# A change to a kernel

A Trainium2 kernel in raw Bass for eight cores. Each change is traced through the code before it is run; then its result is given, and at the end why.

## The inputs

From the reference program:

~~~python
kernel_name = 'mk_conv_seq_d1_conv_nchw256_4ce75c'
_drawn_inputs = setup_inputs
def setup_inputs(seed: int = 0):
    np.random.seed(seed)
    _w = jnp.asarray
    def _rec_inputs():
        import jax
        import jax.numpy as jnp
        _gk = jax.random.key(seed)
        x = -0.0002928 + 1 * jax.random.normal(jax.random.fold_in(_gk, 1), (4, 256, 64, 64), jnp.float32)
        return x
    x = _rec_inputs()
    def _L0_conv_setup():
        import jax, jax.numpy as jnp
        import numpy as np
        EPS = 1e-05
        key = jax.random.key(seed)
        ks = jax.random.split(key, 6)
        B, C, H, W = (4, 256, 64, 64)
        Cr = C // 4
        return {'x': jax.random.normal(ks[0], (B, C, H, W), dtype=jnp.float32), 'gamma': jax.random.normal(ks[1], (1,), dtype=jnp.float32), 'w1': jax.random.normal(ks[2], (Cr, C), dtype=jnp.float32) * 0.05, 'b1': jax.random.normal(ks[3], (Cr,), dtype=jnp.float32) * 0.05, 'w2': jax.random.normal(ks[4], (C, Cr), dtype=jnp.float32) * 0.05, 'b2': jax.random.normal(ks[5], (C,), dtype=jnp.float32) * 0.05}
    _L0_conv_all = _L0_conv_setup()
    _L0_conv_in = {k: v for k, v in _L0_conv_all.items() if k in ('gamma', 'w1', 'b1', 'w2', 'b2', )}
    del _L0_conv_all
    return {
        "x": x,
        "L0_conv_gamma": _L0_conv_in["gamma"],
        "L0_conv_w1": _L0_conv_in["w1"],
        "L0_conv_b1": _L0_conv_in["b1"],
        "L0_conv_w2": _L0_conv_in["w2"],
        "L0_conv_b2": _L0_conv_in["b2"],
    }
def setup_inputs(seed=0):
    import zlib
    import numpy as np
    out = dict(_drawn_inputs(seed))
    spreads = {}
    factors = {'L0_conv_w1': 3.122}
    for name, (base, spread) in spreads.items():
        noise = np.random.default_rng([zlib.crc32(name.encode()), seed]).standard_normal(out[name].shape)
        drawn = base * np.exp(spread * noise) if base else spread * noise
        out[name] = jnp.asarray(drawn.astype(out[name].dtype))
    for name, factor in factors.items():
        out[name] = (out[name] * factor).astype(out[name].dtype)
    return out
~~~

## The kernel

This version passes the check below. Parts that the changes do not touch are left out, as marked.

~~~python
import math
from collections import namedtuple
from contextlib import ExitStack
import numpy as np
import concourse.bass as bass
from concourse import mybir
F32 = mybir.dt.float32
F16 = mybir.dt.float16
I32 = mybir.dt.int32
ALU = mybir.AluOpType
ACT = mybir.ActivationFunctionType
AX = mybir.AxisListType
CORES = 8
P = 128
BLK = 512
TPB = BLK // P
RING = 4
# ... lines 18 to 21 left out
EPS = 1e-5
# ... lines 23 to 27 left out
Tile = namedtuple("Tile", "k kind row blk t v acc first last o kept taken pair bank before")
GROUP = 2
PAIR_TILES = 2
def block_order(NB):
    QB = NB // 2
    columns = [b for i in range(QB) for b in (i, QB + i)]
    return [columns[1], columns[0]] + columns[2:]
def tile_order(NB, NT, CH, slots):
    QB, QT = NB // 2, NT // 2
    tiles, accs = [], []
# ... lines 38 to 42 left out
    def add(kind, row, blk, t, pv=False, first=False, last=False, kept=(), taken=(), pair=None):
        nonlocal v, o
        other = kind == "other"
        k = len(tiles)
        bank = k % RING if own0 is None else (k - own0) % (RING - 1)
        tiles.append(Tile(k, kind, row, blk, t, v if pv else None, len(accs) if pv else None, first, last,
                          o if other else None, kept, taken, pair, bank, holds.get(bank)))
        holds[bank] = tiles[-1]
# ... lines 51 to 53 left out
    for g in range((NT - QT) // GROUP):
        for blk in columns if g else block_order(NB):
            inside = [c for c in range((blk - QB) * TPB, (blk - QB + 1) * TPB) if c >= 0]
            for t in range(GROUP):
                taken = tuple((c, unit[c, g]) for c in inside if c < g * GROUP)
                later = sorted({c // PAIR_TILES for c in inside if c >= (g + 1) * GROUP})
                kept = list(zip(later, sorted(free.pop() for _ in later)))
                unit.update({(g * GROUP + t, pair): slot for pair, slot in kept})
                add("other", QT + g * GROUP + t, blk, t, blk < QB, t == 0, t == GROUP - 1, kept=tuple(kept), taken=taken)
            if blk < QB:
                accs.append(blk)
            for c in inside:
                if c < g * GROUP:
# ... lines 67 to 72 left out
    for p in range(len(pairs) + 1):
        if p < len(pairs):
            i, j = pairs[p]
            for t in range(TPB):
                add("direct", i * TPB + t, j, t, True, t == 0, t == TPB - 1, pair=p)
            accs.append(j)
        if p >= 1:
            i, j = pairs[p - 1]
            for t in range(TPB):
                add("flip", j * TPB + t, i, t, True, t == 0, t == TPB - 1, pair=p - 1)
            accs.append(i)
    own0 = len(tiles)
    for i in range(QB):
        for t in range(TPB):
            add("direct", i * TPB + t, i, t, True, t == 0, t == TPB - 1)
        accs.append(i)
    return tiles, accs
def attention_gate_kernel(nc, xt, xq, gamma, w1t, b1, w2t, b2, out):
    NB, _, _, C = xt.shape
    N = NB * BLK
    NT = N // P
    QB, QT = NB // 2, NT // 2
    NQ = N // 2
    R = w1t.shape[1]
    CH = C // P
    assert CH == 2 and NB == 8 and GROUP == 2
    KEEP_SLOTS = 32
    KEEP_COLS = PAIR_TILES * P
    tiles, accs = tile_order(NB, NT, CH, KEEP_SLOTS)
    prepared = block_order(NB)
    place = {b: idx for idx, b in enumerate(prepared)}
    TILES = len(tiles)
    by_v = [tile for tile in tiles if tile.v is not None]
    others = [tile for tile in tiles if tile.o is not None]
    ends = {tile.k: tile for tile in by_v if tile.last}
    keeping = {tile.k: n for n, tile in enumerate(tile for tile in tiles if tile.kept)}
    OTHERS = len(others)
    PER_GROUP = GROUP * NB
# ... lines 111 to 115 left out
    BY_ACT = 3
# ... lines 117 to 120 left out
    for tile in by_v:
        if tile.v >= len(by_v) - Z_LATE:
            continue
        z_copy[tile.v] = tile.t % Z_COPIES
        z_prior[tile.v] = newest.get((tile.blk, z_copy[tile.v]))
        newest[tile.blk, z_copy[tile.v]] = tile.v
    def column(row):
        return place[row // TPB] * TPB + row % TPB
    with ExitStack() as ctx:
        def sb(name, shape, dt):
            return ctx.enter_context(nc.sbuf_tensor(name, shape, dt))
        def sem(name):
            return ctx.enter_context(nc.semaphore(name))
        xh = sb("xh", [P, NT, CH, P], F16)
        xl = sb("xl", [P, NT, CH, P], F16)
        xTh = sb("xTh", [P, NT, C], F16)
        xTl = sb("xTl", [P, NT, C], F16)
        store = sb("store", [P, EXP_SLOTS, BLK], F32)
        x_in = store[:, 0:NB * TPB * C // BLK, :].rearrange("p s n -> p (s n)").rearrange("p (i t c) -> p i t c", i=NB, t=TPB)
# ... lines 140 to 144 left out
        s_wide = weight[:, 0:QB * BLK // 2].bitcast(F16).rearrange("p (i t j) -> p i t j", i=QB, t=TPB)
        found = cacc[:].rearrange("p k n -> p (k n)").bitcast(F16).rearrange("p (t k j) -> p t k j", t=NT, k=CH)
        zsum = sb("zsum", [P, Z_COPIES, NQ], F32)
        shift = sb("shift", [P, NQ], F16)
        TURN_SLOTS = 3
        keep = sb("keep", [P, KEEP_SLOTS, KEEP_COLS], F32)
        xTn = keep[:, 0:TURN_SLOTS * TPB * C // KEEP_COLS, :].rearrange("p s n -> p (s n)").rearrange(
            "p (u t c) -> p u t c", u=TURN_SLOTS, t=TPB)
# ... lines 153 to 160 left out
        identh = sb("identh", [P, P], F16)
# ... lines 162 to 165 left out
        stats = sb("stats", [P, NT, 6], F32)
        mv = sb("mv", [P, NT, 2], F32)
        ve = sb("ve", [P, NT], F32)
        half = sb("half", [P, NT], F32)
        r0 = sb("r0", [P, NT], F32)
        r1 = sb("r1", [P, NT], F32)
        r2 = sb("r2", [P, NT], F32)
        r3 = sb("r3", [P, NT], F32)
        rs = sb("rs", [P, NT], F32)
        offset = sb("offset", [P, BY_ACT * TPB], F32)
        negm = sb("negm", [P, TPB], F32)
        d1 = sb("d1", [P, NT], F32)
        scol = sb("scol", [P, NT], F32)
        nbias = sb("nbias", [P, NT], F32)
        vmin = sb("vmin", [P, 1], F32)
        low = sb("low", [1, 1], F32)
        flag = sb("flag", [1, 1], I32)
        smax = sb("smax", [P, NB], F32)
        srow = sb("srow", [P, NT], F32)
        z_part = sb("z_part", [P, 2, GROUP, NB], F32)
        z_row = sb("z_row", [P, 2, GROUP], F32)
        rz_row = sb("rz_row", [P, 2, GROUP], F32)
# ... lines 188 to 190 left out
        w_pair = sb("w_pair", [P, NT, 2], F16)
# ... lines 192 to 209 left out
        ps = ctx.enter_context(nc.psum_tensor("ps", [P, 8, BLK], F32))
        ACC = RING
        SIDE = RING - 1
        SUM_BANK, MIN_BANK = 7, 6
        W_COL, H_COL, Z_COL = TPB, TPB + NT, TPB + NT + 1
        def side_bank(i):
            return SIDE if i < QB - 1 else 1
        def acc_bank(n):
            return ACC + CH * (n % 2)
        passed = sem("passed")
        x_ld = [sem(f"x_ld{i}") for i in range(NB)]
        par_in = sem("par_in")
        consts = sem("consts")
        par_done = sem("par_done")
        st_done = sem("st_done")
# ... lines 225 to 244 stand in the diff
        turned_ps = sem("turned_ps")
        wide_ps = sem("wide_ps")
        shift_across = [sem(f"shift_across{i}") for i in range(1, QB)]
        shift_done = sem("shift_done")
# ... lines 249 to 252 left out
        mx_s = sem("mx_s")
        mx_done = sem("mx_done")
        mx_chain = sem("mx_chain")
# ... lines 256 to 260 left out
        mx_free = sem("mx_free")
# ... lines 262 to 293 left out
        z_ps = sem("z_ps")
        ez_done = sem("ez_done")
        y_ld = [sem(f"y_ld{j}") for j in range(QB)]
        y_done = sem("y_done")
# ... lines 298 to 305 stand in the diff
            i = tile.o // GROUP + BY_ACT
# ... lines 307 to 314 stand in the diff
            return z_added[v % E_SLOTS], 16 * (v // E_SLOTS + 1)
        def wait_apart(eng, *waits):
            for s, value in waits:
                eng.wait_ge(s, value)
            eng.sem_inc(passed, 1)
        z_wide = e_ring[:, by_v[-1].v % E_SLOTS, :]
        def copies_by(tile):
            if tile.pair is not None:
                return len(keeping) + tile.pair * TPB + tile.t + 1
            return len(keeping) + PAIRS * TPB + tile.blk * (TPB - 1) + min(tile.t + 1, TPB - 1)
        def cols(blk):
            return slice(blk * BLK, (blk + 1) * BLK)
        def channels(x, k, row, n):
            return x[:, row:row + n, k, :]
        def wide(frm):
            return frm.rearrange("p (t j) -> p t j", j=P)
        @block.sync
        def _(sp):
            for i, b in enumerate(prepared):
                sp.dma_start(x_in[:, i], xt[b]).then_inc(x_ld[i], 16)
            sp.dma_start(w1T[:], w1t.rearrange("(k p) r -> p k r", p=P)).then_inc(par_in, 16)
            sp.dma_start(w2T[:], w2t).then_inc(par_in, 16)
            sp.dma_start(b1c[:], b1.rearrange("(r a) -> r a", a=1)).then_inc(par_in, 16)
# ... lines 338 to 353 stand in the diff
            for j in range(QB):
                sp.dma_start(y[:, j], xq[j]).then_inc(y_ld[j], 16)
            for j in range(QB):
                for k in range(CH):
                    wait_apart(sp, (y_done, j * CH + k + 1))
                    sp.dma_start(out[j][:, k], y[:, j, k]).then_inc(y_out, 16)
            sp.wait_ge(y_out, 16 * CH * QB)
        @block.gpsimd
        def _(pool):
            nc.gpsimd.memset(identf[:], 0.0).then_inc(consts, 1)
            nc.gpsimd.memset(half[:], -0.5).then_inc(consts, 1)
            nc.gpsimd.memset(ones[:], 1.0).then_inc(consts, 1)
            nc.gpsimd.memset(ones16[:], 1.0).then_inc(consts, 1)
            nc.gpsimd.memset(zones[:], float(2.0 ** -Z_DOWN)).then_inc(consts, 1)
            nc.gpsimd.memset(zones16[:], float(2.0 ** -Z_DOWN)).then_inc(consts, 1)
# ... lines 369 to 400 stand in the diff
                wait_apart(pool, (e_done, v + 1), prior)
# ... lines 402 to 414 stand in the diff
            for tile in tiles:
# ... lines 416 to 430 stand in the diff
                                                scale=rs[:, n:n + 1])
                last.then_inc(norm_act, 1)
# ... lines 433 to 445 stand in the diff
                act.wait_ge(xs_ps, 1)
# ... lines 447 to 466 stand in the diff
                pair, slot = tile.kept[0]
                n = len(tile.kept)
                a = (pair * PAIR_TILES % TPB) * P
                step = tile.kept[1][1] - slot if n > 1 else 1
                to = keep[:, slot:slot + step * (n - 1) + 1:step, :]
                frm = ps[:, tile.bank, a:a + n * KEEP_COLS].rearrange("p (s n) -> p s n", s=n)
                nc.scalar.copy(to, frm).then_inc(copy_done, 1)
            def row_exps(tile):
# ... lines 475 to 480 left out
                elif tile.o < PER_GROUP:
                    act.wait_ge(*normalised(tile.o // 2))
                if g >= 2 and tile.o % PER_GROUP == 0:
                    act.wait_ge(zrow_done, g - 1)
                n = column(tile.row)
                nc.scalar.activation(store[:, tile.o % EXP_SLOTS, :], ps[:, tile.bank, :], ACT.Exp,
                                     bias=nbias[:, n:n + 1], scale=float(2.0 ** (-2 * XS)),
                                     accum_out=z_part[:, g % 2, tile.t, tile.blk:tile.blk + 1]).then_inc(row_exp, 1)
            def keep_scores(tile):
                act.wait_ge(s_ready, tile.k + 1)
                act.wait_ge(sub_done, tile.v + 1)
                if tile.pair is not None:
                    nc.scalar.copy(s_mem[:, tile.pair % 2, tile.t, :], ps[:, tile.bank, :]).then_inc(copy_done, 1)
                elif tile.t < TPB - 1:
                    later = slice((tile.t + 1) * P, BLK)
                    nc.scalar.copy(s_mem[:, tile.blk % 2, tile.t, later], ps[:, tile.bank, later]).then_inc(copy_done, 1)
# ... lines 497 to 502 left out
                    act.wait_ge(el_done, v - E_SLOTS + 1)
                    act.wait_ge(*added(v - E_SLOTS))
                nc.scalar.activation(e_ring[:, v % E_SLOTS, :], t_ring[:, v % EXPONENTS, :], ACT.Exp).then_inc(e_done, 1)
            def high_weight(j):
# ... lines 507 to 515 stand in the diff
                    exps(tile.v)
                if tile.kind == "other":
                    row_exps(tile)
# ... lines 519 to 525 stand in the diff
                if 0 <= tile.k - (OWN0 - 2 * NB) < NB:
                    high_weight(tile.k - (OWN0 - 2 * NB))
                if tile.k == OWN0 + 2:
                    act.wait_ge(wcol_ps, 1)
                    nc.scalar.copy(w_pair[:, :, 0], ps[:, SIDE, W_COL:W_COL + NT]).then_inc(wh_done, 1)
            act.wait_ge(zb_done, QB)
            act.wait_ge(el_done, by_v[-1].v + 1)
            nc.scalar.copy(z_wide, ps[:, side_bank(QB - 1), :]).then_inc(zw_done, 1)
# ... lines 534 to 541 left out
        def _(dve):
            count = [0]
            def chained(ins):
# ... lines 545 to 551 left out
                last.then_inc(st_done, 1)
            def variances(i):
                dve.wait_ge(st_done, i + 1)
# ... lines 555 to 564 stand in the diff
                dve.wait_ge(ve_done, n + 1)
                chained(nc.vector.tensor_tensor(r1[:, s], r0[:, s], r0[:, s], ALU.mult))
                chained(nc.vector.tensor_tensor(r2[:, s], r1[:, s], ve[:, s], ALU.mult))
                chained(nc.vector.tensor_scalar(r3[:, s], r2[:, s], -0.5 * 2 ** XS, 1.5 * 2 ** XS, ALU.mult, ALU.add))
                chained(nc.vector.tensor_tensor(rs[:, s], r3[:, s], r0[:, s], ALU.mult))
            def tokens(to, i):
                for t in range(TPB):
                    n = i * TPB + t
                    last = nc.vector.tensor_scalar(to[:, t, :], x_in[:, i, t, :], mv[:, n, 0:1], rs[:, n:n + 1],
# ... lines 574 to 602 stand in the diff
            chained(nc.vector.reciprocal(d1[:], ve[:]))
            nc.vector.tensor_scalar(nbias[:], d1[:], C * EPS, ES * math.log(2.0) - C, ALU.mult, ALU.add)
            nc.vector.tensor_scalar(scol[:], d1[:], -C * EPS, C - ES * math.log(2.0), ALU.mult, ALU.add)
            dve.wait_ge(vminT, 1)
            nc.vector.tensor_reduce(low[:], ps[0:1, MIN_BANK, 0:P], AX.X, ALU.min).then_inc(fchain, 1)
            dve.wait_ge(fchain, 1)
            nc.vector.tensor_scalar(flag[:], low[:], VAR_SAFE, None, ALU.is_lt).then_inc(flag_done, 1)
            wait_apart(dve, (flag_done, 1))
            search = dve.alloc_register("search_dve")
# ... lines 612 to 624 stand in the diff
                        dve.wait_ge(mx_turn, i)
                        dve.wait_ge(mx_xh, i)
                    tokens(searched, i).then_inc(mx_norm, 1)
# ... lines 628 to 653 stand in the diff
                nc.vector.tensor_copy(s_wide[:, i], scol[:, n:n + TPB].unsqueeze(2).broadcast_to([P, TPB, P])
                                      ).then_inc(wide_done, 1)
            def sub(tile):
                dve.wait_ge(s_ready, tile.k + 1)
                if tile.o is not None and tile.o < PER_GROUP and tile.t == 0:
                    dve.wait_ge(*((shift_across[tile.blk - 1], 16) if tile.blk else (shift_done, 1)))
                if tile.v >= EXPONENTS:
                    dve.wait_ge(e_done, tile.v - EXPONENTS + 1)
                nc.vector.scalar_tensor_tensor(t_ring[:, tile.v % EXPONENTS, :], ps[:, tile.bank, :], float(2.0 ** (-2 * XS)),
                                               shift[:, cols(tile.blk)], ALU.mult, ALU.subtract).then_inc(sub_done, 1)
            def low_part(v):
# ... lines 665 to 667 left out
                nc.vector.tensor_tensor(el_ring[:, v % RING, :], e_ring[:, v % E_SLOTS, :], eh_ring[:, v % RING, :],
                                        ALU.subtract).then_inc(el_done, 1)
            def add_context(tile):
                n, bank = tile.acc, acc_bank(tile.acc)
                dve.wait_ge(pv_done, tile.v + 1)
                to = cacc[:, :, cols(tile.blk)]
                if n < QB:
                    nc.vector.tensor_copy(to, ps[:, bank:bank + CH, :]).then_inc(acc_done, 1)
                else:
                    dve.wait_ge(acc_done, n)
                    nc.vector.tensor_tensor(to, to, ps[:, bank:bank + CH, :], ALU.add).then_inc(acc_done, 1)
            def row_sums(g):
                dve.wait_ge(row_exp, (g + 1) * PER_GROUP)
                nc.vector.tensor_reduce(z_row[:, g % 2, :], z_part[:, g % 2], AX.X, ALU.add).then_inc(zrow_done, 1)
# ... lines 682 to 684 left out
            def add_weight(tile):
                g = tile.o // PER_GROUP
                to = weight[:, cols(tile.blk)]
# ... lines 688 to 690 left out
                if g == 0 and tile.t == 0:
                    nc.vector.tensor_scalar(to, frm, rz_row[:, 0, 0:1], None, ALU.mult).then_inc(w_done, 1)
                else:
                    nc.vector.scalar_tensor_tensor(to, frm, rz_row[:, g % 2, tile.t:tile.t + 1], to, ALU.mult, ALU.add
                                                   ).then_inc(w_done, 1)
            def whole_sums(i):
                for s in range(Z_COPIES):
                    dve.wait_ge(*added(newest[i, s]))
                nc.vector.tensor_tensor(zsum[:, 0, cols(i)], zsum[:, 0, cols(i)], zsum[:, 1, cols(i)], ALU.add
                                        ).then_inc(zt_done, 1)
            def own_sums(i):
# ... lines 702 to 704 left out
                nc.vector.tensor_scalar(rz_pair[:, 0, :], rz[:], float(2.0 ** (ZS - Z_DOWN)), None, ALU.mult).then_inc(rchain, 1)
                dve.wait_ge(rchain, 3 * i + 2)
                nc.vector.scalar_tensor_tensor(rz_pair[:, 1, :], rz[:], float(2.0 ** (ZS - Z_DOWN)), rz_pair[:, 0, :],
                                               ALU.mult, ALU.subtract).then_inc(rchain, 1)
# ... lines 709 to 714 left out
            def normalise_context(i):
# ... lines 716 to 723 left out
                for k in range(CH):
                    to = cacc[:, k, cols(i)]
                    nc.vector.scalar_tensor_tensor(to, to, float(2.0 ** -(XS + ZS)), by, ALU.mult, ALU.mult,
                                                   accum_out=csum[:, k, i:i + 1]).then_inc(cn_done, 1)
            def last_context():
                dve.wait_ge(pv_done, by_v[-1].v + 1)
                for k in range(CH):
                    nc.vector.scalar_tensor_tensor(t_ring[:, k, :], ps[:, acc_bank(len(accs) - 1) + k, :], float(2.0 ** -(XS + ZS)),
                                                   z_wide, ALU.mult, ALU.mult,
                                                   accum_out=csum[:, k, QB:QB + 1]).then_inc(cn_done, 1)
            def low_weight(j):
# ... lines 735 to 743 stand in the diff
                if tile is not None and tile.v is not None:
                    sub(tile)
                after = k - LAG - OWN0
# ... lines 747 to 750 left out
                if waiting is not None:
                    low_part(waiting)
                waiting = tile.v if tile is not None else None
# ... lines 754 to 763 stand in the diff
                w = k - PAIR0 + OTHERS if tile is None or tile.o is None else tile.o
                if 0 <= w - W_LAG < OTHERS:
                    add_weight(others[w - W_LAG])
                if w % PER_GROUP == 0 and 1 <= w // PER_GROUP <= GROUPS:
                    row_sums(w // PER_GROUP - 1)
                if 0 <= k - 1 - (OWN0 - 2 * NB) < NB:
                    low_weight(k - 1 - (OWN0 - 2 * NB))
                if k == OWN0 + 3:
                    dve.wait_ge(wh_done, 1)
                    nc.vector.tensor_tensor(w_pair[:, :, 1], ps[:, SIDE, W_COL:W_COL + NT], w_pair[:, :, 0], ALU.subtract
                                            ).then_inc(wp_done, 1)
                if k == OWN0 + TPB + CH:
                    dve.wait_ge(o_ps, 1)
                    nc.vector.tensor_reduce(osum[:], ps[:, SIDE, 0:2 * CH].rearrange("p (k a) -> p k a", k=CH),
                                            AX.X, ALU.add).then_inc(gchain, 1)
# ... lines 779 to 781 left out
                    nc.vector.scalar_tensor_tensor(base[:], osum[:], float(2.0 ** -XS), xsum[:], ALU.mult, ALU.add
# ... lines 783 to 791 left out
            nc.vector.tensor_reduce(ctot[:], csum[:, :, 0:QB], AX.X, ALU.add).then_inc(gchain, 1)
            dve.wait_ge(gchain, 3)
            nc.vector.tensor_tensor(pool_in[:], ctot[:], base[:], ALU.add).then_inc(pin_done, 1)
            last_context()
            dve.wait_ge(cn_done, (QB + 1) * CH)
            to = cacc[:, :, cols(QB - 1)]
            nc.vector.tensor_tensor(to, to, t_ring[:], ALU.add).then_inc(cn_last, 1)
            dve.wait_ge(ez_done, CH)
            nc.vector.tensor_scalar(ez1[:], ez[:], 1.0, None, ALU.add).then_inc(gchain, 1)
# ... lines 801 to 804 left out
            nc.vector.tensor_scalar(gcw[:], cw[:], gam[:], None, ALU.mult).then_inc(gchain, 1)
            dve.wait_ge(gchain, 6)
            for j in range(QB):
# ... lines 808 to 810 left out
                for k in range(CH):
                    nc.vector.scalar_tensor_tensor(y[:, j, k, :], cacc[:, k, cols(j)], gcw[:, k:k + 1], y[:, j, k, :],
                                                   ALU.mult, ALU.add).then_inc(y_done, 1)
        @block.tensor
        def _(pe):
            def sums_x(i):
                pe.wait_ge(x_ld[i], 16)
                for t in range(0, TPB, CH):
                    last = nc.tensor.matmul(ps[0:1, SUM_BANK, :], ones[:], x_in[:, i, t:t + CH, :].rearrange("p t c -> p (t c)"),
                                            start=(i == 0 and t == 0), stop=(i == NB - 1 and t == TPB - CH))
# ... lines 821 to 829 stand in the diff
                before = tile.before
                if before is None:
                    return
                if before.kind == "other":
                    pe.wait_ge(row_exp, before.o + 1)
                if before.kept:
                    pe.wait_ge(copy_done, keeping[before.k] + 1)
                if before.kind == "direct":
# ... lines 838 to 866 stand in the diff
                    kept = [keep[:, unit, :] for _, unit in tile.taken]
                    copies = sum(1 for at in keeping if at < tile.k - tile.o % PER_GROUP)
                else:
                    kept = [s_mem[:, tile.blk % 2, u, :] for u in range(tile.t if tile.pair is None else 0)]
                    copies = copies_by(tile) - (tile.t < TPB - 1)
                new = len(kept) * P
                if new < BLK:
                    for k in range(CH):
                        for a, c in ((xh, xh), (xh, xl), (xl, xh)):
                            last = nc.tensor.matmul(wide(ps[:, slot, new:]), a[:, tile.row, k, :],
                                                    channels(c, k, tile.blk * TPB + len(kept), TPB - len(kept)),
                                                    start=(k == 0 and a is xh and c is xh), stop=(k == CH - 1 and a is xl))
                if kept:
                    pe.wait_ge(copy_done, copies)
                for i, scored in enumerate(kept):
                    last = nc.tensor.transpose(ps[:, slot, i * P:(i + 1) * P], scored[:, tile.t * P:(tile.t + 1) * P], identf[:])
                last.then_inc(s_ready, 1)
# ... lines 884 to 890 left out
            def context(tile):
                bank = acc_bank(tile.acc)
                pe.wait_ge(el_done, tile.v + 1)
# ... lines 894 to 905 stand in the diff
                                                start=(tile.first and a is xTh and c is eh_ring),
                                                stop=(tile.last and c is el_ring))
                last.then_inc(pv_done, 1)
# ... lines 909 to 928 left out
            def spread_sums(i):
                pe.wait_ge(rz_done, i + 1)
                for t in range(TPB):
                    for a in range(2):
                        last = nc.tensor.matmul(ps[:, side_bank(i), t * P:(t + 1) * P], rz_wide[:, a, t, :], identh[:],
                                                start=(a == 0), stop=(a == 1))
                last.then_inc(zb_done, 1)
            def weight_columns():
                pe.wait_ge(wl_cast, NB)
                pe.wait_ge(sub_done, tiles[OWN0 - 1].v + 1)
                for t in range(NT):
# ... lines 940 to 943 left out
            def other_sums(k, part):
                pe.wait_ge(wp_done, 1)
                o = 2 * k
                for t in range(part * QT, (part + 1) * QT):
                    nc.tensor.matmul(ps[:, SIDE, o:o + 2], xTh[:, t, k * P:(k + 1) * P], w_pair[:, t, :],
                                     start=(t == 0), stop=False)
                    nc.tensor.matmul(ps[:, SIDE, o:o + 1], xTl[:, t, k * P:(k + 1) * P], w_pair[:, t, 0:1],
                                     start=False, stop=(t == NT - 1))
            def token_sums():
                for k in range(CH):
                    for t in range(CH):
                        last = nc.tensor.matmul(ps[:, SIDE, 2 * CH + k:2 * CH + k + 1], x_row[0:1, t, k * P:(k + 1) * P],
                                                ones[0:1, :], start=(t == 0), stop=(t == CH - 1))
# ... lines 957 to 980 stand in the diff
                    for k in range(CH):
                        for t in range(TPB):
                            last = nc.tensor.transpose(ps[:, ACC + k, t * P:(t + 1) * P], searched[:, t, k * P:(k + 1) * P],
                                                       identf[:])
                    last.then_inc(mx_turn, 1)
                with pe.Fori(0, NT) as r:
                    for u in range(QB):
                        pe.wait_ge(mx_free, 1)
                        pe.sem_inc(mx_free, -1)
                        for j in range(2):
                            for k in range(CH):
# ... lines 992 to 1001 stand in the diff
                    if tiles[k].kind == "flip":
                        flipped(tiles[k])
                    else:
                        scores(tiles[k])
# ... lines 1006 to 1010 left out
                done = tiles[k - LAG] if k >= LAG else None
# ... lines 1012 to 1039 left out
def kernel(x, L0_conv_gamma, L0_conv_w1, L0_conv_b1, L0_conv_w2, L0_conv_b2):
# ... lines 1041 to 1043 left out
    B, C, H, W = x.shape
    N = H * W
    NB, QB, CH = N // BLK, N // BLK // 2, C // P
# ... lines 1047 to 1054 left out
    for core in range(CORES):
        b, h = divmod(core, CORES // B)
        tokens = np.roll(x[b].reshape(C, N), -h * (N // 2), axis=1)
        xt = np.ascontiguousarray(tokens.reshape(C, NB, TPB, P).transpose(1, 3, 2, 0))
# ... lines 1059 to 1069 left out
~~~

## The check

Each version is built for the chip and then run in the instruction-level simulator with its race detector on. The run must end, and the outputs must be finite and agree with the reference within bounds. A version can fail by a data race, a semaphore race, a deadlock, NaN or inf, wrong values, a read of memory that it has not written, or a refusal by the build. The simulator fills memory that was never written with NaN and refuses most reads of bytes that still belong to an earlier tile. The race detector takes semaphore waits and drains, with what follows from them, as order. Queue order serves between TensorE's matmuls and transposes, except in the row-tile case below; on another engine it does not order a compute instruction's write after an earlier compute instruction's read, whatever the distance. It also counts as data races, when nothing orders them, two engines on one PSUM bank and 32-partition quadrant, reads included; two matmuls from different row tiles of one tiling mode into one bank and quadrant; and two Pool instructions in which different Q7 cores both read or both write the same 16 partitions, the cores being counted from each operand's start partition. A wait on an engine's compute instruction covers its earlier compute instructions. Most reads of SBUF or PSUM bytes last written under another tensor's name are refused, padding included.

## Change 1, to the kernel above

~~~diff
--- before.py
+++ after.py
@@ -225,20 +225,17 @@
         ag_done = sem("ag_done")
         ve_done = sem("ve_done")
         pow_done = sem("pow_done")
-        rs_done = sem("rs_done")
         rs_pool = sem("rs_pool")
         pchain = sem("pchain")
         norm_act = sem("norm_act")
         norm_done = sem("norm_done")
-        xTh_act = sem("xTh_act")
-        xTh_pool = sem("xTh_pool")
+        xTh_done = sem("xTh_done")
         xTl_done = sem("xTl_done")
         xs_ps = sem("xs_ps")
         xsum_done = sem("xsum_done")
         xrow_done = sem("xrow_done")
-        xh_done = sem("xh_done")
         xl_done = sem("xl_done")
-        xh_across = [sem(f"xh_across{i}") for i in range(2, NB)]
+        xh_across = [sem(f"xh_across{i}") for i in range(NB)]
         xl_across = [sem(f"xl_across{i}") for i in range(2, NB)]
         dchain = sem("dchain")
         wide_done = sem("wide_done")
@@ -298,8 +295,8 @@
         cn_last = sem("cn_last")
         y_out = sem("y_out")
         block = ctx.enter_context(nc.Block())
-        CHUNKS = [0, 1, 2, 4, 6, 8]
-        ACT_CASTS = BY_ACT + 1
+        CHUNKS = [0, 1, 2, 3, 5, 8]
+        POOL_ROOTS = 3
         def prepares(tile):
             if tile.o is None or tile.o >= PER_GROUP or tile.t != GROUP - 1:
                 return 0
@@ -307,8 +304,6 @@
             return i if BY_ACT < i < NB else 0
         def normalised(i):
             return (norm_act, i + 1) if i < BY_ACT else (norm_done, i - BY_ACT + 1)
-        def cast(i):
-            return (xTh_act, i + 1) if i < ACT_CASTS else (xTh_pool, i - ACT_CASTS + 1)
         def chunk(n):
             return slice(CHUNKS[n] * TPB, CHUNKS[n + 1] * TPB)
         def added(v):
@@ -338,16 +333,18 @@
             with nc.allow_non_contiguous_dma(reason="a few hundred bytes"):
                 sp.dma_start(b2c[:], b2.rearrange("(k p) -> p k", p=P)).then_inc(par_in, 16)
             sp.dma_start(gam[:], gamma.rearrange("(a g) -> a g", a=1).broadcast_to([P, 1])).then_inc(par_in, 16)
-            for i in range(2, NB):
+            for i in range(NB):
                 n = prepared[i] * TPB
-                wait_apart(sp, cast(i))
+                wait_apart(sp, (xTh_done, i + 1))
                 sp.dma_start_transpose(xh[:, n:n + TPB].rearrange("p t k j -> p (t k) j"),
-                                       xTh[:, n:n + TPB, :].rearrange("p t c -> p (t c)")).then_inc(xh_across[i - 2], 16)
+                                       xTh[:, n:n + TPB, :].rearrange("p t c -> p (t c)")).then_inc(xh_across[i], 16)
+                if i < 2:
+                    continue
                 if i - 1 < QB:
                     wait_apart(sp, (wide_done, i))
                     sp.dma_start_transpose(shift[:, cols(i - 1)].rearrange("p (t j) -> p t j", t=TPB),
                                            s_wide[:, i - 1].rearrange("p t j -> p (t j)")).then_inc(shift_across[i - 2], 16)
-                wait_apart(sp, (xTl_done, i + 1))
+                wait_apart(sp, (xTl_done, TPB * (i + 1)))
                 sp.dma_start_transpose(xl[:, n:n + TPB].rearrange("p t k j -> p (t k) j"),
                                        xTl[:, n:n + TPB, :].rearrange("p t c -> p (t c)")).then_inc(xl_across[i - 2], 16)
             wait_apart(sp, (w_done, OTHERS))
@@ -369,32 +366,35 @@
             pool.wait_ge(consts, 6)
             nc.gpsimd.affine_select(out=identf[:], in_=identf[:], compare_op=ALU.not_equal, fill=1.0, base=0,
                                     pattern=[[-1, P]], channel_multiplier=1).then_inc(consts, 1)
+            def guarded(n):
+                pool.wait_ge(ag_done, CHUNKS[n + 1])
+                s = chunk(n)
+                nc.gpsimd.tensor_scalar(ve[:, s], mv[:, s, 1], EPS, None, ALU.add).then_inc(ve_done, 1)
             def power(n):
                 pool.wait_ge(ve_done, n + 1)
                 s = chunk(n)
                 nc.gpsimd.tensor_tensor(r0[:, s], ve[:, s], half[:, s], ALU.pow).then_inc(pow_done, 1)
             def roots(n):
-                s, one = chunk(n), slice(CHUNKS[n] * TPB, (CHUNKS[n] + 1) * TPB)
+                s, first = chunk(n), 5 * n
+                if n:
+                    pool.wait_ge(rs_pool, n)
                 pool.wait_ge(pow_done, n + 1)
                 nc.gpsimd.tensor_tensor(r1[:, s], r0[:, s], r0[:, s], ALU.mult).then_inc(pchain, 1)
-                nc.gpsimd.tensor_scalar(negm[:], mv[:, one, 0], -1.0, None, ALU.mult).then_inc(pchain, 1)
-                pool.wait_ge(pchain, 1)
+                nc.gpsimd.tensor_scalar(negm[:], mv[:, s, 0], -1.0, None, ALU.mult).then_inc(pchain, 1)
+                pool.wait_ge(pchain, first + 1)
                 nc.gpsimd.tensor_tensor(r2[:, s], r1[:, s], ve[:, s], ALU.mult).then_inc(pchain, 1)
-                pool.wait_ge(pchain, 3)
+                pool.wait_ge(pchain, first + 3)
                 nc.gpsimd.tensor_scalar(r3[:, s], r2[:, s], -0.5 * 2 ** XS, 1.5 * 2 ** XS, ALU.mult, ALU.add).then_inc(pchain, 1)
-                pool.wait_ge(pchain, 4)
+                pool.wait_ge(pchain, first + 4)
                 nc.gpsimd.tensor_tensor(rs[:, s], r3[:, s], r0[:, s], ALU.mult).then_inc(pchain, 1)
-                pool.wait_ge(pchain, 5)
-                nc.gpsimd.tensor_tensor(offset[:, one], negm[:], rs[:, one], ALU.mult).then_inc(rs_pool, 1)
-            def high_transposed(i):
-                wait_apart(pool, normalised(i))
-                n = prepared[i] * TPB
-                nc.gpsimd.tensor_copy(xTh[:, n:n + TPB, :], xTn[:, i % TURN_SLOTS]).then_inc(xTh_pool, 1)
-            def low_transposed(i):
-                wait_apart(pool, cast(i))
-                n = prepared[i] * TPB
-                nc.gpsimd.tensor_tensor(xTl[:, n:n + TPB, :], xTn[:, i % TURN_SLOTS], xTh[:, n:n + TPB, :], ALU.subtract
-                                        ).then_inc(xTl_done, 1)
+                pool.wait_ge(pchain, first + 5)
+                nc.gpsimd.tensor_tensor(offset[:, s], negm[:], rs[:, s], ALU.mult).then_inc(rs_pool, 1)
+            def low_transposed(i, tiles=range(TPB)):
+                wait_apart(pool, (xTh_done, i + 1))
+                for t in tiles:
+                    n = prepared[i] * TPB + t
+                    nc.gpsimd.tensor_tensor(xTl[:, n, :], xTn[:, i % TURN_SLOTS, t, :], xTh[:, n, :], ALU.subtract
+                                            ).then_inc(xTl_done, 1)
             def add_sums(tile):
                 v = tile.v
                 prior = (z_zero, 1) if z_prior[v] is None else added(z_prior[v])
@@ -402,13 +402,16 @@
                 nc.gpsimd.dma_start(zsum[:, z_copy[v], cols(tile.blk)], e_ring[:, v % E_SLOTS, :], accum_op=ALU.add
                                     ).then_inc(z_added[v % E_SLOTS], 16)
             nc.gpsimd.memset(zsum[:], 0.0).then_inc(z_zero, 1)
-            power(0)
-            power(1)
+            for n in range(POOL_ROOTS):
+                guarded(n)
+                power(n)
+                roots(n)
             low_transposed(0)
-            power(2)
-            roots(2)
-            low_transposed(1)
+            guarded(3)
             power(3)
+            low_transposed(1, range(0, 2))
+            guarded(4)
+            low_transposed(1, range(2, TPB))
             low_transposed(2)
             power(4)
             low_transposed(3)
@@ -416,15 +419,13 @@
                 if tile.v in z_copy:
                     add_sums(tile)
                 if prepares(tile):
-                    if prepares(tile) >= ACT_CASTS:
-                        high_transposed(prepares(tile))
                     low_transposed(prepares(tile))
         @block.scalar
         def _(act):
             act.wait_ge(consts, 7)
             nc.scalar.copy(identh[:], identf[:]).then_inc(par_done, 1)
             def normalise(i):
-                act.wait_ge(*((rs_done, i + 1) if i < 2 else (rs_pool, 1)))
+                act.wait_ge(rs_pool, i + 1)
                 for t in range(TPB):
                     n = i * TPB + t
                     last = nc.scalar.activation(xTn[:, i, t, :], x_in[:, i, t, :], ACT.Identity, bias=offset[:, n:n + 1],
@@ -433,13 +434,9 @@
             def high_transposed(i):
                 act.wait_ge(*normalised(i))
                 n = prepared[i] * TPB
-                nc.scalar.copy(xTh[:, n:n + TPB, :], xTn[:, i % TURN_SLOTS]).then_inc(xTh_act, 1)
-            def high(i):
-                act.wait_ge(turned_ps, 2 * i + 1)
-                for k in range(CH):
-                    nc.scalar.copy(channels(xh, k, prepared[i] * TPB, TPB), wide(ps[:, ACC + k, :])).then_inc(xh_done, 1)
+                nc.scalar.copy(xTh[:, n:n + TPB, :], xTn[:, i % TURN_SLOTS]).then_inc(xTh_done, 1)
             def low(i):
-                act.wait_ge(turned_ps, 2 * i + 2)
+                act.wait_ge(turned_ps, i + 1)
                 for k in range(CH):
                     nc.scalar.copy(channels(xl, k, prepared[i] * TPB, TPB), wide(ps[:, ACC + k, :])).then_inc(xl_done, 1)
             def row_of_x():
@@ -447,20 +444,20 @@
                 nc.scalar.copy(x_row[:], ps[0:1, SUM_BANK, :].rearrange("p (t c) -> p t c", t=CH)).then_inc(xrow_done, 1)
             normalise(0)
             high_transposed(0)
-            high(0)
             normalise(1)
             high_transposed(1)
+            normalise(2)
             low(0)
-            high(1)
-            normalise(2)
             high_transposed(2)
-            low(1)
             act.wait_ge(par_in, 16 * 5)
             nc.scalar.mul(nb2[:], b2c[:], -1.0).then_inc(par_done, 1)
+            low(1)
+            act.wait_ge(wide_ps, 1)
+            nc.scalar.copy(shift[:, cols(0)], ps[:, MIN_BANK, :]).then_inc(shift_done, 1)
             act.wait_ge(shifts_final, 1)
             def keep_rows(tile):
                 if tile.o == PER_GROUP:
-                    act.wait_ge(xTl_done, NB)
+                    act.wait_ge(xTl_done, TPB * NB)
                 if not tile.kept:
                     return
                 act.wait_ge(s_ready, tile.k + 1)
@@ -507,9 +504,6 @@
                 act.wait_ge(w_done, OTHERS)
                 nc.scalar.copy(wh[:, cols(j)], weight[:, cols(j)]).then_inc(wh_cast, 1)
             for tile in tiles:
-                if tile.k == 1:
-                    act.wait_ge(wide_ps, 1)
-                    nc.scalar.copy(shift[:, cols(0)], ps[:, ACC, :]).then_inc(shift_done, 1)
                 if tile.kind == "direct":
                     keep_scores(tile)
                 if tile.v is not None:
@@ -519,7 +513,7 @@
                     keep_rows(tile)
                     if tile.o == 1:
                         high_transposed(BY_ACT)
-                    if BY_ACT < prepares(tile) < ACT_CASTS:
+                    if prepares(tile):
                         high_transposed(prepares(tile))
                     if tile.o == PER_GROUP // 2 - 1:
                         row_of_x()
@@ -555,10 +549,6 @@
                 for t in range(i * TPB, (i + 1) * TPB):
                     last = nc.vector.bn_aggr(mv[:, t, :], stats[:, t, :])
                 last.then_inc(ag_done, 1)
-            def guarded(n):
-                dve.wait_ge(ag_done, CHUNKS[n + 1])
-                s = chunk(n)
-                nc.vector.tensor_scalar(ve[:, s], mv[:, s, 1], EPS, None, ALU.add).then_inc(ve_done, 1)
             def inverse_roots(n, chained):
                 s = chunk(n)
                 dve.wait_ge(pow_done, n + 1)
@@ -574,29 +564,12 @@
                                                    ALU.subtract, ALU.mult)
                 return last
             def normalise(i):
-                dve.wait_ge(xTl_done, i - TURN_SLOTS + 1)
+                dve.wait_ge(xTl_done, TPB * (i - TURN_SLOTS + 1))
                 tokens(xTn[:, i % TURN_SLOTS], i).then_inc(norm_done, 1)
             dve.wait_ge(consts, 7)
-            def scales(n):
-                inverse_roots(n, chained)
-                s = chunk(n)
-                nc.vector.scalar_tensor_tensor(offset[:, s], mv[:, s, 0], -1.0, rs[:, s], ALU.mult, ALU.mult
-                                               ).then_inc(rs_done, 1)
             for i in range(NB):
                 statistics(i)
-                if i < 2:
-                    variances(i)
-                    guarded(i)
-                    if i == 0:
-                        scales(0)
-                    continue
-                if i == 2:
-                    scales(1)
-                    continue
-                if i % 2:
-                    variances(i - 1)
-                    variances(i)
-                    guarded((i + 1) // 2)
+                variances(i)
             dve.wait_ge(ag_done, NB)
             nc.vector.tensor_reduce(vmin[:], mv[:, :, 1], AX.X, ALU.min).then_inc(vmin_done, 1)
             dve.wait_ge(ve_done, len(CHUNKS) - 1)
@@ -612,13 +585,13 @@
             dve.reg_load(search, flag[0:1, 0:1])
             with dve.If_ne(search, 0):
                 dve.wait_ge(dchain, count[0])
-                dve.wait_ge(rs_pool, 1)
+                dve.wait_ge(rs_pool, POOL_ROOTS)
                 again = [0]
                 def chained_here(ins):
                     again[0] += 1
                     ins.then_inc(mx_roots, 1)
                     dve.wait_ge(mx_roots, again[0])
-                for n in range(3, len(CHUNKS) - 1):
+                for n in range(POOL_ROOTS, len(CHUNKS) - 1):
                     inverse_roots(n, chained_here)
                 for i in range(NB):
                     if i:
@@ -628,26 +601,27 @@
                     dve.wait_ge(mx_norm, i + 1)
                     dve.sem_inc(mx_tokens, 1)
                     dve.wait_ge(mx_turn, i + 1)
-                    n = prepared[i] * TPB
-                    nc.vector.tensor_copy(found[:, n:n + TPB], ps[:, ACC:ACC + CH, :].rearrange("p k (t j) -> p t k j", j=P)
+                    nc.vector.tensor_copy(found[:, i * TPB:(i + 1) * TPB], ps[:, ACC:ACC + CH, :].rearrange("p k (t j) -> p t k j", j=P)
                                           ).then_inc(mx_xh, 1)
                 dve.wait_ge(mx_xh, NB)
                 dve.sem_inc(mx_free, 1)
-                for r in range(NT):
-                    n = column(r)
+                with dve.Fori(0, NT) as r:
                     for u in range(QB):
-                        dve.wait_ge(mx_s, QB * r + u + 1)
+                        dve.wait_ge(mx_s, 1)
+                        dve.sem_inc(mx_s, -1)
                         nc.vector.tensor_reduce(smax[:, u * 2:(u + 1) * 2], ps[:, ACC:ACC + 2, :], AX.X, ALU.max
                                                 ).then_inc(mx_done, 1)
-                        dve.wait_ge(mx_done, QB * r + u + 1)
+                        dve.wait_ge(mx_done, 1)
+                        dve.sem_inc(mx_done, -1)
                         dve.sem_inc(mx_free, 1)
-                    nc.vector.tensor_reduce(srow[:, n:n + 1], smax[:], AX.X, ALU.max).then_inc(mx_chain, 1)
-                    dve.wait_ge(mx_chain, r + 1)
+                    nc.vector.tensor_reduce(srow[:, bass.ds(r, 1)], smax[:], AX.X, ALU.max).then_inc(mx_chain, 1)
+                    dve.wait_ge(mx_chain, 1)
+                    dve.sem_inc(mx_chain, -1)
                 nc.vector.tensor_scalar(nbias[:], srow[:], -2.0 ** (-2 * XS), ES * math.log(2.0), ALU.mult, ALU.add
                                         ).then_inc(mx_chain, 1)
                 nc.vector.tensor_scalar(scol[:], srow[:], 2.0 ** (-2 * XS), -ES * math.log(2.0), ALU.mult, ALU.add
                                         ).then_inc(mx_chain, 1)
-                dve.wait_ge(mx_chain, NT + 2)
+                dve.wait_ge(mx_chain, 2)
             dve.sem_inc(shifts_final, 1)
             def widen(i):
                 n = place[i] * TPB
@@ -735,9 +709,9 @@
                 dve.wait_ge(wh_cast, j + 1)
                 nc.vector.tensor_tensor(wl[:, cols(j)], weight[:, cols(j)], wh[:, cols(j)], ALU.subtract).then_inc(wl_cast, 1)
             widen(0)
-            dve.wait_ge(rs_pool, 1)
+            widen(1)
+            inverse_roots(POOL_ROOTS, chained)
             normalise(BY_ACT)
-            widen(1)
             waiting = None
             for k in range(TILES + LAG + 2):
                 tile = tiles[k] if k < TILES else None
@@ -754,10 +728,9 @@
                 if k - LAG - 1 in ends and ends[k - LAG - 1] is not by_v[-1]:
                     add_context(ends[k - LAG - 1])
                 if k == GROUP:
-                    inverse_roots(3, chained)
                     widen(2)
                 if k == 2 * GROUP:
-                    inverse_roots(4, chained)
+                    inverse_roots(POOL_ROOTS + 1, chained)
                     widen(3)
                 if tile is not None and prepares(tile):
                     normalise(prepares(tile))
@@ -821,9 +794,8 @@
                 return last
             def turned_shifts():
                 pe.wait_ge(wide_done, 1)
-                pe.wait_ge(xl_done, CH * 2)
                 for t in range(TPB):
-                    last = nc.tensor.matmul(ps[:, ACC, t * P:(t + 1) * P], s_wide[:, 0, t, :], identh[:],
+                    last = nc.tensor.matmul(ps[:, MIN_BANK, t * P:(t + 1) * P], s_wide[:, 0, t, :], identh[:],
                                             start=True, stop=True)
                 last.then_inc(wide_ps, 1)
             def free_bank(tile):
@@ -838,29 +810,22 @@
                     pe.wait_ge(copy_done, copies_by(before))
                 if before.v is not None:
                     pe.wait_ge(sub_done, before.v + 1)
-            def turned(x, i):
+            def turned_low(i):
+                pe.wait_ge(xTl_done, TPB * (i + 1))
+                if i:
+                    pe.wait_ge(xl_done, CH * i)
                 for k in range(CH):
                     for t in range(TPB):
-                        last = nc.tensor.matmul(ps[:, ACC + k, t * P:(t + 1) * P], x[:, prepared[i] * TPB + t, k * P:(k + 1) * P],
+                        last = nc.tensor.matmul(ps[:, ACC + k, t * P:(t + 1) * P], xTl[:, prepared[i] * TPB + t, k * P:(k + 1) * P],
                                                 identh[:], start=True, stop=True)
                 last.then_inc(turned_ps, 1)
-            def turned_high(i):
-                pe.wait_ge(*cast(i))
-                if i:
-                    pe.wait_ge(xl_done, CH * i)
-                turned(xTh, i)
-            def turned_low(i):
-                pe.wait_ge(xTl_done, i + 1)
-                pe.wait_ge(xh_done, CH * (i + 1))
-                turned(xTl, i)
             def scores(tile):
                 free_bank(tile)
                 if tile.o is not None and tile.o < PER_GROUP and tile.t == 0:
+                    pe.wait_ge(xh_across[place[tile.blk]], 16)
                     if place[tile.blk] < 2:
-                        pe.wait_ge(xh_done, CH * (place[tile.blk] + 1))
                         pe.wait_ge(xl_done, CH * (place[tile.blk] + 1))
                     else:
-                        pe.wait_ge(xh_across[place[tile.blk] - 2], 16)
                         pe.wait_ge(xl_across[place[tile.blk] - 2], 16)
                 slot = tile.bank
                 if tile.kind == "other":
@@ -894,12 +859,12 @@
                 if tile.first and tile.acc >= 2:
                     pe.wait_ge(acc_done, tile.acc - 1)
                 if tile.v == 0:
-                    pe.wait_ge(xTl_done, 1)
+                    pe.wait_ge(xTl_done, TPB)
                     pe.wait_ge(shift_done, 1)
                 if tile.first and tile.acc == 1:
                     pe.wait_ge(xrow_done, 1)
                 if tile.o == 2 * PER_GROUP:
-                    pe.wait_ge(xTl_done, NB)
+                    pe.wait_ge(xTl_done, TPB * NB)
                 for k in range(CH):
                     for a, c in ((xTh, eh_ring), (xTl, eh_ring), (xTh, el_ring)):
                         last = nc.tensor.matmul(ps[:, bank + k, :], a[:, tile.row, k * P:(k + 1) * P], c[:, tile.v % RING, :],
@@ -957,24 +922,18 @@
                 last.then_inc(o_ps, 1)
             pe.wait_ge(consts, 7)
             pe.wait_ge(par_done, 1)
-            for i in range(3):
+            for i in range(NB - 2):
                 sums_x(i)
-            turned_high(0)
-            sums_x(3)
             turned_low(0)
-            sums_x(4)
-            turned_high(1)
-            scores(tiles[0])
-            scores(tiles[1])
-            sums_x(5)
+            sums_x(NB - 2)
             pe.wait_ge(vmin_done, 1)
             nc.tensor.matmul(ps[0:1, MIN_BANK, 0:P], vmin[:], identf[:], start=True, stop=True).then_inc(vminT, 1)
-            turned_low(1)
+            scores(tiles[0])
             wait_apart(pe, (flag_done, 1))
             search = pe.alloc_register("search_pe")
             pe.reg_load(search, flag[0:1, 0:1])
             with pe.If_ne(search, 0):
-                pe.wait_ge(xl_done, CH * 2)
+                pe.wait_ge(xl_done, CH)
                 with pe.Fori(0, NB):
                     pe.wait_ge(mx_tokens, 1)
                     pe.sem_inc(mx_tokens, -1)
@@ -992,10 +951,11 @@
                                 last = nc.tensor.matmul(wide(ps[:, ACC + j, :]), found[:, bass.ds(r, 1), k, :],
                                                         channels(found, k, (u * 2 + j) * TPB, TPB), start=(k == 0), stop=(k == CH - 1))
                         last.then_inc(mx_s, 1)
+                pe.wait_ge(mx_free, 1)
+            turned_low(1)
+            scores(tiles[1])
             turned_shifts()
             for k in range(GROUP, TILES + LAG):
-                if k == 3 * GROUP:
-                    sums_x(NB - 2)
                 if k == 3 * GROUP + 1:
                     sums_x(NB - 1).then_inc(xs_ps, 1)
                 if k < TILES:
~~~

### Trace

**Step 1. Hunks in order.**
- Semaphores: `rs_done`, `xTh_act`, `xTh_pool`, `xh_done` go. `xTh_done` comes, and `xh_across` grows from 6 to 8.
- `CHUNKS = [0, 1, 2, 3, 5, 8]`, `POOL_ROOTS = 3`; `cast` goes.
- SP: all eight blocks of `xh` come by DMA transpose; `xTl_done` is counted per token tile.
- Pool: `guarded` arrives, `roots` runs three times, `low_transposed` splits per tile, `high_transposed` leaves.
- Act: three normalisations wait on `rs_pool`; Act makes every `xTh`; the shift copy moves ahead of the tile loop and reads bank 6.
- DVE: statistics become a plain loop; `inverse_roots` only for chunks 3 and 4; the search becomes a `Fori` in place order; `widen(1)` moves up.
- PE: only `xTl` is turned (banks 4, 5); `turned_shifts` uses `MIN_BANK`; `sums_x`, scores and the search are reordered.

**Step 2. Shapes and counts in Pool `roots`.** Chunks 0, 1, 2 are one block each, so `s` is 0:4, 4:8, 8:12. `negm` is [P, 4] and `offset` is [P, 12]; both fit. Each call adds five to `pchain` (r1, negm, r2, r3, rs), so `first` = 0, 5, 10. For n=1, `r2` waits for 6, `r3` for 8, `rs` for 9 and `offset` for 10. Is `negm` overwritten while the previous `offset` reads it? `pool.wait_ge(rs_pool, n)` precedes the next call's instructions and completes that read. All `pchain` increments come from Pool in its own order.

**Step 3. `ve` has a new writer.** `guarded(n)` waits `ag_done, CHUNKS[n + 1]`: 1, 2, 3, 5, 8. DVE gives one `ag_done` per block, on the last `bn_aggr`. `power(n)` waits `ve_done, n + 1`. DVE's reciprocal over all of `ve` waits for 5, so all five chunks exist. Operands are SBUF, legal for Pool.

Can `guarded(4)` be stuck behind something needing DVE's later work? Before it stand `low_transposed(0)` and half of `low_transposed(1)`, which need `xTh_done` 1 and 2. Act makes these after `rs_pool` 1 and 2, without PE or the shifts. No cycle forms.

**Step 4. Act's start.** `normalise(2)` is followed by `low(0)`, needing `turned_ps` 1. PE reaches `turned_low(0)` after `sums_x(0..5)`, and it needs `xTl_done` 4 from `low_transposed(0)`. Then `high_transposed(2)` gives `xTh_done` 3, releasing Pool's `low_transposed(2)` and `power(4)`.

`low(1)` needs `turned_ps` 2. PE gets there after `vmin_done`, `scores(tiles[0])` and `flag_done`. Tile 0 is block 4, place 0: it needs `xh_across[0]` at 16 and `xl_done` 2, both from finished work. `turned_low(1)` needs `xTl_done` 8, which follows `guarded(4)` on Pool. Act next waits `wide_ps`, which needs `wide_done` from `widen(0)` on DVE, after the flag; DVE waits on nothing from Act there. The chain ends.

**Step 5. PSUM banks.** Do banks 4 and 5 collide? Between `turned_low(0)` and `turned_low(1)` stands `pe.wait_ge(xl_done, CH * i)`, so Act's two copies are done. Accumulator 0 first writes 4 and 5 after `shift_done`; that Act copy follows `low(1)`, so its reads are covered.

Bank 6: the vmin transpose is read by DVE for `low`; `flag_done` follows and PE waits on it before `turned_shifts`. Accumulator 1 uses banks 6 and 7 and waits `xrow_done`, an Act instruction later than the shift copy. `sums_x` stays in bank 7, start at block 0 and stop at block 7; only the place of block 6 moved, so the sum is the same. The Trainium skill's page on PSUM asks for a guard by bank and quadrant; each pair has one. Ready scores use banks 0 and 1.

**Step 6. The three `xTn` slots.** DVE `normalise(3)` rewrites slot 0 and waits `xTl_done` 4; `normalise(7)` rewrites slot 1 and waits 20. Pool's counts run in block order, with block 1 as 2+2, so 4·(i−2) means block i−3 is subtracted. Act's copy of that block is also covered, since `low_transposed` waited on `xTh_done`. Act's `keep` writes into these bytes from group 1 wait for 32, all eight blocks. Which slots group 0 uses depends on the free list, in left-out lines untouched by the change.

**Step 7. The pipeline of later blocks.** `inverse_roots(3)` covers blocks 3 and 4, before `normalise(3)` and k=3's `normalise(4)`. `inverse_roots(4)` runs at k=4, before k=5's `normalise(5)`. It needs `pow_done` 5, reached in step 4.

Act casts block 3 at o=1, 4 at o=3, 5 at o=5, 6 at o=7, 7 at o=9. Pool subtracts 4 to 7 at those same tiles. SP for i=2 needs `wide_done` 2, from `widen(1)`; i=3 needs 3, from k=2; i=4 needs 4, from k=4. PE's tile 4 needs place 2, tile 8 place 4, tile 14 place 7. At k=4, `sub` needs tile 4's score and `shift_across[0]`, both from SP's i=2, which needs no `widen` beyond the second. Each supplier stands earlier than its consumer.

**Step 8. Other readers and the x alias.** `store` slot o holds half of x block o//2. Act waits `normalised(o//2)`, and `s_ready` of the tile covers PE's `sums_x` of that block: block 6 is now earlier, block 7 is at k=7 before tile 14's score. DVE's statistics precede `shifts_final`. Context for v=0 reads rows of block 4, place 0; `xTl_done` at `TPB` is exactly that block, and its `xTh` is implied. From group 2 the wait is 32.

**Step 9. DMA transposes.** All of them are issued from SP, one stream, so the DMA page's warning about two transposing streams does not apply. Each has its own semaphore, and the destination layout (t k) j matches the later blocks'. PE waits for the full 16.

**Step 10. `shifts_final` is a sequencer increment.** Does it cover `nbias` and `scol`? DVE waits on `flag_done`, a later DVE instruction than both, before it. Closed.

**Step 11. The search branch.** `found` is now filled by place and `r` walks places, so `srow[:, bass.ds(r, 1)]` agrees with `column(...)` for `nbias`. Semaphores are drained to zero per trip: `mx_s`, `mx_done`, `mx_chain`; the last wait for 2 fits two increments. `mx_free` gets 1 + NT·QB and loses NT·QB, so PE's closing wait for 1 follows DVE's last bank read. Unit-scale normal x gives variances near 1, so the branch is probably not taken; `VAR_SAFE` itself is left out.

**Step 12. Weighing.** No fault was met. The riskiest new access is the shift in bank 6, between the vmin row and accumulator 1; `wait_apart(pe, (flag_done, 1))` closes one side and `pe.wait_ge(xrow_done, 1)` the other. Residual doubt lies in the `Fori` on DVE being built and in left-out lines. The forecast is a pass.

Verdict before the run: it passes the check (chance of passing: 86 in 100).

### Result

The version passed the check. It also gave the right result on a Trainium2 chip.

## Why change 1 passed

A near version read memory that it had not written, or went out of bounds:

~~~text
RuntimeError: Attempt to read data for sbuf tensor xTl (id: 9) accessed memory that's uninitialized
~~~

From that version to this one:

~~~diff
--- before.py
+++ after.py
@@ -415,4 +415,5 @@
             low_transposed(2)
             power(4)
+            low_transposed(3)
             for tile in tiles:
                 if tile.v in z_copy:
~~~

The change counts `xTl_done` once per token tile: block i is taken as ready at `TPB * (i + 1)`. A count names no block, so this holds only if Pool subtracts all blocks in place order. `prepares` returns only 4 to 7, so blocks 0 to 3 must be subtracted before Pool's tile loop, and `low_transposed(3)` closes that set. SP's wait for 16 is then met by block 3's own writes.

The near version lacks only that line. Its first three blocks give 12, and `low_transposed(4)` then brings the count to 16 although place 3, block 5, was never subtracted. SP's i=3 wait passes, and its transpose reads rows 20 to 23 of `xTl`, which nothing wrote. The message names `xTl` as uninitialized but not the reader; that transpose is the likely one, since the PE waits for 32 would stay at 28. The rule comes from the code: a shared counter proves which block is done only while every earlier block is counted.

The new bank-6 shift is also guarded, by `flag_done` before it and `xrow_done` after it. The pass rests on the simulator, and the result adds a right answer on a chip.

The trace in hindsight. One remark is false on recount: step 5 says "only the place of block 6 moved", but `sums_x(4)` and `sums_x(5)` also moved ahead of `turned_low(0)`, and `sums_x(5)` ahead of the first scores too. The blocks are still added in the same order, so its conclusion stands. Step 6 decided it: "4·(i−2) means block i−3 is subtracted" checks as 4 for i=3 and 20 for i=7. Its claim that counts run in block order rests on `low_transposed(3)`, which the trace never quotes; step 7 places blocks 4 to 7 and leaves block 3's subtraction unsaid, the very line the near version lacks. Steps 6 and 11 rested in part on left-out lines, the free list and `VAR_SAFE`. The result settles that the build accepts the DVE `Fori` and that these inputs run correctly. Whether the search branch was taken is not shown.

To carry over. When a wait on one shared counter stands for "block i is ready", list every call that increments it and check that each block is produced once and in order, including those that fall between a prologue and a loop.
